# A change to a kernel

A Trainium2 kernel in raw Bass. Each change is traced through the code before it is run; then its result is given, and at the end why.

## The inputs

From the reference program:

~~~python
kernel_name = 'mk_gnn_resnorm_d4_gnn_r8_95ef42'
~~~

The reference program's inputs, by name, type and shape:

~~~text
x: float32 [12500, 128]
src: int32 [200000]
dst: int32 [200000]
edge_weight: float32 [200000]
L1_gnn_W_conv: float32 [128, 128]
L1_gnn_b_conv: float32 [128]
L1_gnn_gate_W: float32 [128, 64]
L1_gnn_gate_b: float32 [64]
L1_gnn_W1: float32 [64, 128, 256]
L1_gnn_b1: float32 [64, 256]
L1_gnn_W2: float32 [64, 256, 128]
L1_gnn_b2: float32 [64, 128]
L1_gnn_bn_gamma: float32 [128]
L1_gnn_bn_beta: float32 [128]
L3_gnn_W1: float32 [128, 128]
L3_gnn_b1: float32 [128]
L3_gnn_W2: float32 [128, 128]
L3_gnn_b2: float32 [128]
L3_gnn_Wres: float32 [128, 128]
L3_gnn_bres: float32 [128]
~~~

## The kernel

This version passes the check below. Parts that the changes do not touch are left out, as marked.

~~~python
from contextlib import ExitStack
import concourse.bass as bass
from concourse import mybir
N, D, E = 12500, 128, 200000
P = 128
NT = -(-N // P)
NPAD = NT * P
TB = 7
NB = NT // TB
BW = TB * P
LASTN = N - (NB - 1) * BW
KC = 4
GE = KC * P
NG = -(-E // GE)
# ... lines 15 to 93 left out
def program(nc, x, src, dst, edge_weight, W_conv, b_conv, gate_W, gate_b, W1e, b1e, W2e, b2e,
            bn_gamma, bn_beta, W1, b1, W2, b2, Wres, bres, out):
    f32, bf16, i32, u32 = mybir.dt.float32, mybir.dt.bfloat16, mybir.dt.int32, mybir.dt.uint32
    f16 = mybir.dt.float16
# ... lines 98 to 100 left out
    with ctx:
# ... lines 102 to 114 left out
        acc = sb("acc", [P, ACC2])
# ... lines 116 to 128 left out
        before = sb("before", [P, P])
# ... lines 130 to 144 left out
        def part(t, at, shape, dt=None):
            n = 1
            for m in shape:
                n *= m
            v = t[:, at:at + (-(-n // 2) if dt in (bf16, f16) else n)]
            if dt is not None:
                v = v.bitcast(dt)
            names = "abcde"[:len(shape)]
            if len(shape) == 1:
                return v
            sizes = {c: m for c, m in zip(names[1:], shape[1:])}
            return v.rearrange(f"p ({' '.join(names)}) -> p {' '.join(names)}", **sizes)
# ... lines 157 to 175 left out
        at0 = 10240 + 5 * NQ
# ... lines 177 to 196 left out
        low_hot = part(acc, ACC2 - LOW * NCOLP // 2, (NCOLP // LANES, LOW, LANES), bf16)
# ... lines 198 to 207 left out
        tile_col = part(shared, 1546, (UQ,))
        assert HIGH * NCOLP // 2 <= 10240 and 1546 + UQ <= NCOL
        tile_row = work[0:1, 3096:3096 + NU2].bitcast(i32)
        pos_t = part(shared, 0, (NCOL,))
        past_key = part(shared, 8192, (NKEY,))
        dst_n, bits_hi, bits_lo = (part(shared, 2048 + n * NCOL, (NCOL,), i32) for n in range(3))
        wide = NT * max(WIDTH)
        stage = part(shared, NCOL, (2, PACK * wide), bf16)
        at0 = NCOL + PACK * wide
        rhs = [part(shared, at0, (2 * wide,), bf16), part(work, 4000, (2 * wide,), bf16)]
        lhs = part(shared, at0 + wide, (2, KC, P), bf16)
        key = part(shared, at0 + wide + KC * P, (NKEY,))
        assert at0 + wide + KC * P + NKEY <= 11392 and 4000 + wide <= 6192
        assert all(CHUNKS_OF[n] * NT * WIDTH[n] <= 2 * wide for n in range(len(SPANS)))
        iota_c = part(work, 2066, (wide,), f16)
        assert wide % 2 == 0 and 2066 + wide // 2 <= 3096
        ring = part(shared, 0, (RING, TB * max(COLS)), bf16)
        at0 = RING * TB * max(COLS) // 2
        x3_two = part(shared, at0, (2, TB, PARTS, D), bf16)
        rest = part(shared, at0 + TB * PARTS * D, (3, D))
        held_more = at0 + TB * PARTS * D + 3 * D
        assert held_more <= 10752
        rows2 = part(shared, 0, (R2, LU * 2, T0W))
        hot2 = part(shared, R2 * LU * 2 * T0W, (2, LU * 2, P))
        assert R2 * LU * 2 * T0W + 2 * LU * 2 * P <= NCOL + PACK * wide
        iota_one = part(work, 2066, (P,))
        acc_rows = acc[:, 0:NT * T0W].rearrange("p (t d) -> p t d", d=T0W)
        ident_b = part(acc, 0, (P,), bf16)
        at0 = P // 2
        edge_cols = part(acc, at0, (3, NCOL), bf16)
        at0 += 3 * NCOL // 2
        cols = part(acc, at0, (2, KC), bf16)
        hot0 = part(acc, at0 + KC, (2, KC, P))
        window0 = part(acc, at0 + KC + 2 * GE, (3, T0W))
        at0 += KC + 2 * GE + 3 * T0W
        bucket_oh = part(acc, at0, (3, KC, NBK), f16)
        at0 += 3 * KC * NBK // 2
        ranked_oh = part(acc, at0, (KC, NBK))
        at0 += KC * NBK
        base_bc = part(acc, at0, (NG,), i32)
        ubase_bc = part(acc, at0 + NG, (NU,), i32)
        at0 += NU
        low_key = part(acc, at0 + NG, (NKEY,))
        assert at0 + NG <= ACC2 - LOW * NCOLP // 2
        at0 += NG + NKEY
        node_lo, node_hi = (part(acc, at0 + n * NG, (NG,)) for n in range(2))
        node_i = part(acc, at0 + 2 * NG, (3, NG), i32)
        at0 += 5 * NG
        before_h, ones_h, ident_h, unit_h = (part(acc, at0 + n * P // 2, (P,), f16) for n in range(4))
        at0 += 4 * P // 2
# ... lines 258 to 263 stand in the diff
        e_at = 0
        def e_part(shape):
            nonlocal e_at
            n = 1
            for m in shape:
                n *= m
            e_at += n
            return part(shared, e_at - n, shape)
        e_rows, e_y = e_part((QUAD, UT, XW)), e_part((QUAD, UT, D))
        e_pair = e_part((QUAD, UT)).bitcast(i32)
        e_w1, e_w2 = e_part((QUAD, DH)), e_part((QUAD, 2, D))
        e_b2, e_bias = e_part((QUAD, D)), e_part((2, 2))
        e_rows_t, e_hid = e_part((2, UROWS)), e_part((2, 2, UROWS))
        assert e_at <= 10752
        blank = small[:, 9:13, :].rearrange("p a t -> p (a t)")[:, 0:3 * T0W]
        flat = lambda a, n: small[:, a:a + n, :].rearrange("p a t -> p (a t)")
        u_one, u_n, u_incl, u_past, u_prod = (small[:, n, 0:NE] for n in (4, 5, 8, 9, 13))
        u_nt = flat(6, 2)[0:NE, 0:P]
        u_col = small[:, 14, 0:14]
        u_quads = small[:, 16, 1:2].bitcast(i32)
        unit_row = flat(10, 6)[0:1, 0:2 * UNITS].bitcast(i32)
        quads = small[0:1, 16, 0:1].bitcast(i32)
        msg = part(work, 0, (SLOTS, KC, D))
        rows0 = part(work, 0, (3, KC, T0W))
        hot, hot_x = part(work, 3072, (3, KC, SW)), part(work, 3072, (KC, WIN))
        held_at = 3072 + 3 * KC * SW
        held = [part(work, held_at + sum(COLS[0:n]), (COLS[n],)) for n in range(BANKS - 1)]
        held.append(part(shared, held_more, (COLS[BANKS - 1],)))
        tile_words = PARTS * D // 2
        in_work = (6192 - held_at) // tile_words
        assert in_work >= TB and held_more + (2 * TB - in_work) * tile_words <= 10752
        spare = [part(work, held_at + n * tile_words, (PARTS, D), bf16) if n < in_work else
                 part(shared, held_more + (n - in_work) * tile_words, (PARTS, D), bf16) for n in range(2 * TB)]
        def x3(b, j):
            if b in (BLOCKS - 4, BLOCKS - 3):
                return spare[(b - (BLOCKS - 4)) * TB + j]
            return x3_two[:, b % 2, j, :, :]
        assert held_at + sum(COLS[0:BANKS - 1]) <= 6192 and held_more + COLS[BANKS - 1] <= 10752
        rel_x = part(work, 6192, (KC,))
        idx_x = part(work, 6196, (KC,), i32)
        b1_rows = work[0:NE, 5376:5376 + DH]
        w_conv_t = part(work, 5376 + DH, (D,))
        gate_w = part(work, 5376 + DH + D, (NE,))
        extra_f = work[0:1, 4656:4656 + NG]
        far_f = work[0:1, 5824:5824 + NG]
        hist_lo = part(work, 2 * TB * T0W, (2, P), f16)
        hist_hi = part(work, 2 * TB * T0W + P, (2, NT), f16)
        assert 2 * TB * T0W + P + NT <= 2066 and 3096 + NU2 <= 4000
        slot = part(work, 0, (7, TB, D))
        slot_w = part(work, 0, (7, BW))
# ... lines 314 to 329 left out
        pp = [ctx.enter_context(nc.psum_tensor(f"pp{n}", [P, 1024], f32)) for n in range(4)]
        win = [pp[0][:, 0:512], pp[0][:, 512:1024]]
        hist = pp[1][:, 512:512 + NT]
# ... lines 333 to 356 left out
        bucket_step, bucket_mm = sem("bucket_step"), sem("bucket_mm")
# ... lines 358 to 369 left out
        z_go, z_cols, z_win, z_taken = (sem(f"extra0_{n}") for n in ("go", "cols", "win", "taken"))
        hot_ready, hist_ready = sem("hot_ready"), sem("hist_ready")
        summed, hist_summed = sem("summed"), sem("hist_summed")
        added = sem("added")
        layer_done = sem("layer_done")
# ... lines 375 to 407 left out
        rows_made_by = lambda b: b + 1 if isinstance(b, int) and b < KEY1 else b + 4
# ... lines 409 to 422 left out
        def after(eng, s, n):
            if not isinstance(n, int) or n > 0:
# ... lines 425 to 475 left out
        def there(g):
            return not isinstance(g, int) or g < NG
# ... lines 478 to 509 left out
        LAST = NG - 1
# ... lines 511 to 541 left out
        def _(sp):
# ... lines 543 to 578 left out
            def load_bases(turn):
                for s in range(SLOTS if not isinstance(turn, int) or turn < TURNS else 1):
                    bases[s] = sp.value_load(base_row[0:1, ds(turn * SLOTS + s, 1)], min_val=0, max_val=N - 1)
            def load_window(g, s, turn):
                after(sp, taken, g - 2)
                sp.dma_start(window0[:, s % 3, :], table0[ds(bases[s], WIN), :]).then_inc(window_in[s % 3], 16)
                if isinstance(g, int) and g < SLOTS:
# ... lines 586 to 609 left out
            def clear_sums(b, layer):
                sp.wait_ge(y_ready, layer * NB + b + 1)
                sp.dma_start(acc[:, ds(b * BW, BW)].rearrange("p (t d) -> p t d", d=D),
                             zeros[:, 0:D].unsqueeze(1).to_broadcast([P, TB, D])).then_inc(cleared, 16)
            def store_table(layer):
# ... lines 615 to 620 left out
                if layer == 1:
                    sp.dma_start(acc[:, NPAD:ACCW], zeros[:, 0:WIN]).then_inc(cleared, 16)
# ... lines 623 to 686 left out
        def _(pool):
# ... lines 688 to 781 left out
            def scatter(g, s, turn):
                if isinstance(g, int):
# ... lines 784 to 804 left out
            pool.memset(acc[:, ZEROED:ACC2], 0.0).then_inc(acc_zero, 1)
# ... lines 806 to 820 left out
            def unit_pairs(u, s, q):
                if isinstance(u, int):
# ... lines 823 to 853 left out
        def _(act):
# ... lines 855 to 927 left out
            def rows_extra(g, j):
                take(act, z_taken)
# ... lines 930 to 999 left out
            def keep_new(b, s, turn):
# ... lines 1001 to 1003 left out
                act.activation(acc[:, ds(b * BW, BW)].rearrange("p (t d) -> p t d", d=D), send_x[:, s, 0, :, 0:D], ACT.Copy).then_inc(c_kept, 1)
# ... lines 1005 to 1022 left out
            def keep_sum(b, s, turn):
                act.wait_ge(k_sum, b + 1)
                act.activation(acc[:, ds(b * BW, BW)], slot_w[:, 4 + s, :], ACT.Copy).then_inc(k_kept, 1)
# ... lines 1026 to 1042 left out
            def store_out(b, s, turn):
                act.wait_ge(x_ready, 3 * NB + b + 1)
                whole = BW if not isinstance(b, int) or b < NB - 1 else BW - P
# ... lines 1046 to 1051 left out
        def _(pe):
# ... lines 1053 to 1077 left out
            for n in range(LOW):
                i = pe.matmul(pp[0][:, 512 + n * HIGH:512 + (n + 1) * HIGH], fold[:, n:n + 1].to_broadcast([P, P]), lane_total,
                              start=True, stop=True)
            i.then_inc(bucket_mm, 1)
            pe.wait_ge(bucket_step, 9)
            pe.transpose(pp[0][0:LOW * HIGH, 640:640 + P], n_units, ident[:, :]).then_inc(bucket_mm, 1)
            pe.wait_ge(bucket_step, 10)
            pe.matmul(pp[0][:, 768:768 + LOW * HIGH], n_units_t, before[0:LOW * HIGH, 0:LOW * HIGH], start=True, stop=True).then_inc(bucket_mm, 1)
            pe.wait_ge(bucket_step, 14)
            pe.wait_ge(rel_down, NQ)
            for n in range(UQ):
                i = pe.matmul(pp[2][0:1, n * P:(n + 1) * P], tile_col[:, n:n + 1], ident[:, :], start=True, stop=True)
            i.then_inc(bucket_mm, 1)
            pe.wait_ge(w_act, 2)
            pe.wait_ge(w_dve, 1)
            pe.matmul(pp[1][:, 512:512 + NE], w_conv_t[:, :], gate_w[:, :], start=True, stop=True)
            pe.matmul(pp[1][:, 512 + NE:512 + 2 * NE], bn_wide[:, 0, :], gate_w[:, :], start=True, stop=True).then_inc(w_pe, 1)
            def spread_rel(cs):
                for k in range(KC):
                    i = pe.matmul(along_ps[:, k * P:(k + 1) * P], cols[:, cs, k:k + 1].to_broadcast([P, P]), ident_b,
                                  start=True, stop=True)
                return i
            def take_rows(ws, hs):
                for k in range(KC):
                    i = pe.matmul(row_at(picked_ps, k), hot0[:, hs, k, :], window0[:, ws, :], start=True, stop=True)
                return i
            def rel_of(g, s):
                pe.wait_ge(cols_ready, g + 1)
                after(pe, hot0_ready, g)
                spread_rel(s % 2).then_inc(spread, 1)
            def rank_in(g, s):
                pe.wait_ge(bucket_hot, g + 1)
                after(pe, rank_read, g)
                after(pe, before_kept, g)
                pe.matmul(ranks, before_h, bucket_oh[:, s % 3, :, :], start=True, stop=False)
                for d in range(1, KC):
                    pe.matmul(ranks[:, d:KC, :], ones_h, bucket_oh[:, s % 3, 0:KC - d, :], start=False, stop=False)
                pe.matmul(ranks, ones_h, seen[:, s % 2, :].unsqueeze(1).to_broadcast([P, KC, NBK]), start=False, stop=False)
                pe.matmul(ranks, unit_h, unit_base_h.unsqueeze(1).to_broadcast([P, KC, NBK]), start=False, stop=True).then_inc(ranked, 1)
            def count_before(g, s):
                pe.matmul(before_ps, ident_h, seen[:, s % 2, :], start=True, stop=False)
                for k in range(KC):
                    i = pe.matmul(before_ps, ident_h, bucket_oh[:, s % 3, k, :], start=False, stop=(k == KC - 1))
                i.then_inc(before_up, 1)
            def take_group(g, s, turn):
                pe.wait_ge(hot0_ready, g + 1)
                pe.wait_ge(window_in[s % 3], 16 * (2 * turn + s // 3 + 1))
                after(pe, weighted, g)
                take_rows(s % 3, s % 2).then_inc(taken, 1)
# ... lines 1127 to 1133 stand in the diff
                for j in range(NS[n]):
                    m = min(hs, NT - j * hs)
                    if j >= REGIONS:
                        pe.wait_ge(evicted, u * SLICES + (EVICTED0 + j - (REGIONS - 1)))
                    elif not isinstance(u, int) or u:
                        pe.wait_ge(evicted, u * SLICES + (EVICTED0 + (NS[n] - 1 - SLICES if j == 0 else 0)))
                    for k in range(CHUNKS_OF[n]):
                        at = (k * NT + j * hs) * w
                        i = pe.matmul(region[(s * NS[n] + j) % REGIONS][:, 0:m * w], lhs[:, s % 2, k, :],
                                      rhs[s % 2][:, at:at + m * w], start=(k == 0), stop=(k == CHUNKS_OF[n] - 1))
                    i.then_inc(sliced, marks(n, j))
            def products0(g, s, turn, n, stored):
                next_of = lambda n: ((s + n) % SLOTS, turn + (s + n) // SLOTS)
                if there(g + 1):
                    rank_in(g + 1, next_of(1)[0])
                    count_before(g + 1, next_of(1)[0])
                    take_group(g + 1, *next_of(1))
                if there(g + 2):
                    rel_of(g + 2, next_of(2)[0])
                if there(g + 1):
                    count_in(g + 1, next_of(1)[0])
                if n is not None:
                    count_units(g, s, turn, n)
            def products_extra(g, j):
                take(pe, z_cols)
                spread_rel(0).then_inc(z_spread, 1)
# ... lines 1160 to 1166 stand in the diff
                pe.wait_ge(s, n)
            rel_of(0, 0)
            pe.wait_ge(bucket_step, 15)
            rank_in(0, 0)
            count_before(0, 0)
            rel_of(1, 1)
            take_group(0, 0, 0)
# ... lines 1174 to 1179 stand in the diff
                for u in range(LU):
                    for j in range(2):
                        m = pe.matmul(row_at(unit_ps[i % 2], u), hot2[:, i % 2, 2 * u + j, :], rows2[:, i % R2, 2 * u + j, :],
                                      start=(j == 0), stop=(j == 1))
                m.then_inc(unit_summed, 1)
            def sums(layer):
                def window(at, rs, of, chunks, width):
                    for k in range(chunks):
                        i = pe.matmul(win[at][:, 0:width], msg[:, rs, k, :], of[:, k, :],
                                      start=(k == 0), stop=(k == chunks - 1))
                    return i
                def products(m):
                    q, at = divmod(m, TB * PARTS)
                    b, c = chunk_at(q)
                    h, part3 = divmod(at, PARTS)
                    n, w = b // NB * BANKS + c, WIDTH[b // NB * BANKS + c]
                    if c == 0 and part3 == 0:
                        pe.wait_ge(low_made, LOW0 + (layer - 1) * TILES + b * TB + h + 1)
                    if at == 0:
                        pe.wait_ge(chunk_in[q % RING], CHUNK0[q % RING] + 16 * ((layer - 1) * (CHUNKS // RING) + q // RING + 1))
                        if b == 0:
                            pe.wait_ge(unit_added, ADDED0 + (layer - 1) * NU)
                        if b == NB:
                            pe.wait_ge(held_made, HELD0 + (layer - 1) * BANKS + c + 1)
                    i = pe.matmul(bank[c][:, 0:COLS[n]].rearrange("p (k w) -> p k w", w=PACK * w), x3(b, h)[:, part3, :],
                                  ring[:, q % RING, 0:TB * COLS[n]].rearrange("p (k h w) -> p k h w", h=TB, w=PACK * w)[:, :, h, :],
                                  start=(b % NB == 0 and at == 0), stop=(b % NB == NB - 1 and at == TB * PARTS - 1))
                    if at == TB * PARTS - 1:
                        i.then_inc(chunk_done, 1)
                for step in range(SPARSE):
                    for m in range(products_by(step), products_by(step + 1)):
                        products(m)
                    pe.wait_ge(msg_in[step % SLOTS], msg_at(layer, step))
                    after(pe, added, (layer - 1) * SPARSE + step - 1)
                    pe.wait_ge(hot_ready, (layer - 1) * SPARSE + step + 1)
                    window(step % 2, step % SLOTS, hot[:, step % 3, :, :], chunks_in(step), SW).then_inc(summed, 1)
                pe.wait_ge(added, layer * SPARSE)
                flag = pe.value_load(any_far[0:1, 0:1], min_val=0, max_val=NT)
                with pe.If(flag > 0):
                    with pe.Fori(0, NG) as g:
                        n = pe.value_load(far_row[0:1, ds(g, 1)], min_val=0, max_val=NT)
                        with pe.If(n > 0):
                            with pe.Fori(0, n):
                                pe.wait_ge(x_hot, 1)
                                pe.sem_clear(x_hot)
                                window(0, 0, hot_x, KC, WIN).then_inc(x_sum, 1)
            sums(1)
            def product1(b, s, turn):
                pe.wait_ge(c_staged, b + 1)
# ... lines 1229 to 1335 left out
        def _(dve):
# ... lines 1337 to 1395 left out
            dve.memset(rel_t[:, LAST * KC + KLAST:NCOL], -1.0)
            dve.memset(rel_t[EREST % P:P, LAST * KC + KLAST - 1:LAST * KC + KLAST], -1.0).then_inc(rel_down, 1)
# ... lines 1398 to 1413 left out
            for to, n, value in ((edge_cols[:, 0, :], NCOL, float(NT)), (low_d, NCOLP, -1.0)):
                dve.memset(to[:, LAST * KC + KLAST:n], value)
                dve.memset(to[EREST % P:P, LAST * KC + KLAST - 1:LAST * KC + KLAST], value)
# ... lines 1417 to 1471 left out
            dve.tensor_copy(n_units_t, pp[0][0:LOW * HIGH, 640:640 + P]).then_inc(bucket_step, 1)
            dve.wait_ge(bucket_mm, 4)
            dve.wait_ge(bucket_step, 9)
            past_ps = pp[0][:, 768:768 + LOW * HIGH]
            dve.tensor_copy(unit_base_h, past_ps[:, 0:NBK])
            dve.tensor_scalar(fill_row[:, NT:NBK], past_ps[0:1, NT:NBK], float(SU), None, ALU.mult)
            dve.tensor_tensor(unit_end, past_ps[:, 0:NT], n_units[:, 0:NT], ALU.add).then_inc(bucket_step, 1)
            dve.wait_ge(bucket_step, 11)
            dve.tensor_scalar(last_row, unit_end, float(SU), -float(SU), ALU.mult, ALU.add).then_inc(bucket_step, 1)
            dve.memset(unit_base_h[:, NT:NBK], float(DUMP // SU))
            dve.wait_ge(bucket_step, 12)
            dve.tensor_scalar(fill_row[:, 0:NT], last_row[0:1, :], 0.0, None, ALU.max)
            for n in range(UQ):
                i = dve.tensor_scalar(past_unit[:, n, :], unit_end, -float(n * P), col[:, 5:6], ALU.add, ALU.is_le)
            i.then_inc(bucket_step, 1)
            assert FILLS_LISTED == 13
            dve.wait_ge(bucket_step, 13)
            dve.tensor_reduce(tile_col, past_unit, AX.X, ALU.add).then_inc(tiles_counted, 1)
            dve.wait_ge(tiles_counted, TILE0 + 1)
            dve.tensor_scalar(tile_col, tile_col, float(T0W), None, ALU.mult).then_inc(bucket_step, 1)
            dve.wait_ge(bucket_mm, 5)
            dve.tensor_copy(tile_row, pp[2][0:1, 0:NU2]).then_inc(bucket_step, 1)
            dve.wait_ge(numbers_in, 16 * NUMBERS_IN)
            dve.tensor_copy(extra_f[:, :], extra_row[:, :])
            dve.tensor_copy(far_f[:, :], far_row)
            dve.tensor_copy(far_base[:, 0:GD], base_row[:, 0:GD])
            dve.tensor_scalar(far_base[:, GD:NG], base_row[:, GD:NG], float(SW), None, ALU.add).then_inc(prep, 1)
            dve.wait_ge(prep, PREP_STEPS + 1)
            dve.tensor_reduce(extra_f[:, 0:1], extra_f[:, :], AX.X, ALU.max)
            dve.tensor_reduce(far_f[:, 0:1], far_f[:, :], AX.X, ALU.max).then_inc(prep, 1)
            dve.wait_ge(prep, PREP_STEPS + 2)
            dve.tensor_copy(any_extra[:, :], extra_f[:, 0:1])
            dve.tensor_copy(any_far[:, :], far_f[:, 0:1]).then_inc(prep, 1)
            dve.wait_ge(consts_made, 10)
            dve.wait_ge(numbers_out, 16 * NUMBERS_OUT)
            dve.wait_ge(src_up, NQ)
            dve.wait_ge(w_up, NQ)
            dve.wait_ge(src_down, NQ)
            dve.wait_ge(rel_down, NQ + 1)
            dve.tensor_tensor(dst_n.rearrange("p (g k) -> p g k", k=KC), rel_t[:, :].rearrange("p (g k) -> p g k", k=KC),
                              base_bc.unsqueeze(2).to_broadcast([P, NG, KC]), ALU.add).then_inc(bits_ready, 1)
            dve.wait_ge(bits_ready, 1)
            for k, c, z, u in ((KC, 0, KC * WHOLE, slice(0, WHOLE)), (2, KC * WHOLE, NKEY, slice(WHOLE, NU))):
                i = dve.tensor_tensor(key[:, c:z].rearrange("p (u k) -> p u k", k=k), dst_n[:, c:z].rearrange("p (u k) -> p u k", k=k),
                                      ubase_bc[:, u].unsqueeze(2).to_broadcast([P, (z - c) // k, k]), ALU.subtract)
            i.then_inc(key_step, 1)
            dve.tensor_scalar(node_i[:, 0, :], base_bc, col[:, 5:6], None, ALU.add)
            dve.tensor_copy(before_h, before[:, :])
            dve.tensor_copy(ones_h, ones[:, :])
# ... lines 1521 to 1526 stand in the diff
            dve.tensor_scalar(node_i[:, 1, :], node_i[:, 0, :], P - 1, None, ALU.bitwise_and)
            dve.tensor_scalar(node_i[:, 2, :], node_i[:, 0, :], shift, None, ALU.arith_shift_right).then_inc(bits_ready, 1)
            dve.wait_ge(bits_ready, 3)
            dve.tensor_copy(node_lo, node_i[:, 1, :])
            dve.tensor_copy(node_hi, node_i[:, 2, :])
            dve.wait_ge(key_step, KEY1 + 1)
            dve.tensor_copy(low_key, bits_lo[:, 0:NKEY])
            for n in range(len(SPANS)):
                of = slice(C0[n], C0[n + 1])
                dve.tensor_scalar(past_key[:, of], key[:, of], float(WIDTH[n]), MASKED, ALU.is_ge, ALU.mult)
                i = dve.scalar_tensor_tensor(key[:, of], bits_hi[:, of], WIDTH[n] / P, key[:, of], ALU.mult, ALU.add)
            i.then_inc(key_step, 1)
            dve.wait_ge(key_step, KEY1 + 2)
            dve.scalar_tensor_tensor(key, past_key, -float(CENTRE), key, ALU.add, ALU.add).then_inc(key_step, 1)
            dve.wait_ge(key_step, KEY1 + 3)
            dve.tensor_scalar(edge_cols[:, 1, :], bits_lo, 1.0, None, ALU.add)
            dve.tensor_copy(edge_cols[:, 2, :], rel_t[:, :])
            dve.tensor_scalar(dst_n, bits_hi, 1.0 / P, None, ALU.mult).then_inc(bits_ready, 1)
            dve.wait_ge(bits_ready, 4)
            dve.scalar_tensor_tensor(src_t[:, :], bits_lo, float(NT), dst_n, ALU.mult, ALU.add).then_inc(bits_ready, 1)
            dve.wait_ge(bits_ready, 5)
            with dve.Fori(1, NB // 2) as i:
                for half in range(2):
                    table0_rows(2 * i + half, half, i)
            dve.wait_ge(weights_in, 9 * 16)
            dve.tensor_copy(bn_wide[:, 0, :], col[:, 0:1].to_broadcast([P, P])).then_inc(w_dve, 1)
            dve.wait_ge(w_pe, 2)
            dve.tensor_copy(w_gcn[:, D:D + NE], pp[1][:, 512:512 + NE])
            dve.tensor_tensor(gateb_bc[:, :], gateb_bc[:, :], pp[1][:, 512 + NE:512 + 2 * NE], ALU.add).then_inc(w_dve, 1)
            def by_node(hs):
                return dve.tensor_scalar(hot0[:, hs, :, :].rearrange("p k e -> p (k e)"), along_ps, col[:, 5:6], 0.0,
                                         ALU.is_equal, ALU.add, accum_out=in_window[:, hs:hs + 1])
            def count_nodes(g, hs, high):
                dve.tensor_scalar(hist_lo[:, hs, :], iota_b[:, :], node_lo[:, ds(g, 1)], None, ALU.is_equal)
                return dve.tensor_scalar(hist_hi[:, hs, :], iota_b[:, 0:NT], high, in_window[:, hs:hs + 1], ALU.is_equal, ALU.mult)
            def columns(g, s):
                after(dve, spread, g - 1)
                dve.tensor_copy(cols[:, s % 2, :], edge_cols[:, 2, ds(g * KC, KC)]).then_inc(cols_ready, 1)
            def buckets_of(g, s):
                after(dve, ranked, g - 1)
                dve.tensor_tensor(bucket_oh[:, s % 3, :, :], iota_b[:, 0:NBK].unsqueeze(1).to_broadcast([P, KC, NBK]),
                                  edge_cols[:, 0, ds(g * KC, KC)].unsqueeze(2).to_broadcast([P, KC, NBK]), ALU.is_equal).then_inc(bucket_hot, 1)
            def nodes_of(g, s):
                dve.wait_ge(spread, g + 1)
                after(dve, taken, g - 1)
                by_node(s % 2).then_inc(hot0_ready, 1)
            def rank_of(g, s):
                dve.wait_ge(ranked, g + 1)
                dve.tensor_tensor(ranked_oh, bucket_oh[:, s % 3, :, :], ranks, ALU.mult).then_inc(rank_read, 1)
            def count_of(g, s):
                after(dve, hist_summed, g - 1)
# ... lines 1578 to 1582 left out
            def unit_hots(u, s, turn, n):
                if not isinstance(u, int) or u > 1:
                    dve.wait_ge(sliced, u * SLICES + (SLICED0 - SLICES))
                chunks, span = CHUNKS_OF[n], NT * WIDTH[n]
                for k in range(chunks):
                    at = u * chunks + (C0[n] - U0[n] * chunks + k)
                    dve.tensor_scalar(lhs[:, s % 2, k, :], iota_b[:, :], low_key[:, ds(at, 1)], None, ALU.is_equal)
                    i = dve.tensor_scalar(rhs[s % 2][:, k * span:(k + 1) * span], iota_c[:, 0:span], key[:, ds(at, 1)], None, ALU.is_equal)
                i.then_inc(unit_hot, 1)
            def compare(g, s, turn, n, stored):
                slot_of = lambda n: (s + n) % SLOTS
                if there(g + 1):
                    nodes_of(g + 1, slot_of(1))
                if there(g + 3):
                    columns(g + 3, slot_of(3))
                if there(g + 2):
                    buckets_of(g + 2, slot_of(2))
                if there(g + 1):
                    rank_of(g + 1, slot_of(1))
                    count_of(g + 1, slot_of(1))
                    row_of(g + 1)
                if n is not None:
                    unit_hots(g, s, turn, n)
            def step(i):
                i.then_inc(z_step, 1)
                take(dve, z_step)
            def begin_extra(g):
                step(dve.tensor_copy(rel_x[:, :], rel_t[:, ds(g * KC, KC)]))
                step(dve.tensor_copy(hi_x, node_hi[:, ds(g, 1)]))
            def compare_extra(g, j):
                step(dve.tensor_scalar(rel_x[:, :], rel_x[:, :], -float(WIN), None, ALU.add))
                dve.sem_inc(z_go, 1)
                step(dve.tensor_scalar(hi_x, hi_x, 1.0, None, ALU.add))
                dve.tensor_copy(cols[:, 0, :], rel_x[:, :]).then_inc(z_cols, 1)
                take(dve, z_spread)
                step(by_node(0))
                step(dve.tensor_scalar(miss_x[:, 0, :], rel_x[:, :], 0.0, float(FAR), ALU.is_lt, ALU.mult))
                step(dve.tensor_scalar(miss_x[:, 1, :], rel_x[:, :], float(WIN), float(FAR), ALU.is_ge, ALU.mult))
                step(dve.tensor_tensor(miss_x[:, 0, :], miss_x[:, 0, :], miss_x[:, 1, :], ALU.add))
                step(dve.tensor_tensor(idx[:, 0, :], miss_x[:, 0, :], pos_t[:, ds(g * KC, KC)], ALU.add))
                count_nodes(g, 0, hi_x).then_inc(z_hot, 1)
                take(dve, z_done)
            columns(0, 0)
            columns(1, 1)
            buckets_of(0, 0)
            buckets_of(1, 1)
            nodes_of(0, 0)
            columns(2, 2)
            rank_of(0, 0)
            count_of(0, 0)
            row_of(0)
            spans(dve, compare)
            extra_windows(dve, compare_extra, begin_extra)
            dve.sem_inc(layer_done, 1)
            dve.memset(acc[:, 0:ZEROED], 0.0)
            dve.tensor_scalar(col[:, 6:7], col[:, 5:6], 1.0, None, ALU.add)
            dve.tensor_scalar(iota_one, iota[:, :], 1.0, None, ALU.add).then_inc(acc_zero, 1)
            dve.tensor_scalar(key, key, MASKED - CENTRE, None, ALU.is_ge).then_inc(key_step, 1)
            dve.wait_ge(key_step, KEY0 + 4)
            dve.scalar_tensor_tensor(rel_t[:, 0:NKEY], rel_t[:, 0:NKEY], float(WIN + FAR), key, ALU.add, ALU.mult).then_inc(key_step, 1)
            dve.wait_ge(key_step, KEY0 + 5)
            dve.tensor_scalar(rel_t[:, NKEY:NCOL], rel_t[:, NKEY:NCOL], float(WIN - SW), None, ALU.add)
            dve.tensor_scalar(rel_t[:, 0:NKEY], rel_t[:, 0:NKEY], -float(FAR), None, ALU.add).then_inc(key_step, 1)
            dve.wait_ge(key_step, KEY0 + 6)
            dve.wait_ge(acc_zero, ZERO0 + 2)
            dve.reciprocal(col[:, 7:8], col[:, 6:7]).then_inc(acc_zero, 1)
            def hots_of(i):
                dve.wait_ge(units_in[i % R2], UNITS0[i % R2] + 16 * (i // R2 + 1))
                dve.wait_ge(unit_summed, SUMMED0 + max(i - 1, 0))
                dve.tensor_tensor(hot2[:, i % 2, :, :], iota_one.unsqueeze(1).to_broadcast([P, LU * 2, P]),
                                  rows2[:, i % R2, :, T0W - 1].unsqueeze(2).to_broadcast([P, LU * 2, P]), ALU.is_equal).then_inc(hot2_ready, 1)
            def add_sums(i):
                _, at = nc.values_load_multi_w_load_instructions(
                    tile_row[0:1, LU * i:LU * (i + 1)], engines=[mybir.EngineType.DVE], min_val=0, max_val=NT * T0W,
                    skip_runtime_bounds_check_because="a unit's tile is a count of at most all the tiles")
                dve.wait_ge(unit_summed, SUMMED0 + i + 1)
                for u in range(LU):
                    dve.wait_ge(bucket_added, BUCKET0 + LU * i + u)
                    dve.tensor_tensor(acc[:, ds(at[u], T0W)], acc[:, ds(at[u], T0W)], row_at(unit_ps[i % 2], u), ALU.add)\
                        .then_inc(bucket_added, 1)
            hots_of(0)
            for i in range(I2):
                if i + 1 < I2:
                    hots_of(i + 1)
                add_sums(i)
            def sums(layer):
                first_window, first_unit, first_tile = ((layer - 1) * n for n in (SPARSE, NU, TILES))
                def make_hot(i):
                    after(dve, summed, first_window + i - 2)
                    for k in range(KC):
                        at = (GD + i) * KC + k
                        j = dve.tensor_scalar(hot[:, i % 3, k, :], iota[:, WIN - SW:WIN], rel_t[:, at:at + 1], None, ALU.is_equal)
                    j.then_inc(hot_ready, 1)
                def add_window(at, base, width):
                    return dve.tensor_tensor(acc[:, ds(base, width)], acc[:, ds(base, width)], win[at][:, 0:width], ALU.add)
                def rest_part(n):
                    b, j, t = n // TB, n % TB, n % NT
                    dve.wait_ge(top_made, TOP0 + first_tile + n + 1)
                    dve.wait_ge(low_made, LOW0 + first_tile + max(n - 2, 0))
                    if layer < 3:
                        i = dve.scalar_tensor_tensor(rest[:, n % 3, :], X[:, t, :], in_scale[:, layer - 1, t:t + 1],
                                                     x3(b, j)[:, 0, :], ALU.mult, ALU.subtract)
                    else:
                        i = dve.tensor_tensor(rest[:, n % 3, :], X[:, t, :], x3(b, j)[:, 0, :], ALU.subtract)
                    i.then_inc(rest_made, 1)
# ... lines 1688 to 1696 left out
                def add_units(u0, u1, windows):
# ... lines 1698 to 1701 left out
                    for u in range(u0, u1):
# ... lines 1703 to 1714 left out
                        dve.tensor_tensor(acc[:, ds(base[u], w)], acc[:, ds(base[u], w)], of[:, at:at + w], ALU.add)\
# ... lines 1716 to 1755 left out
                            dve.tensor_copy(idx_x[:, :], src_t[:, ds(g * KC, KC)]).then_inc(x_idx, 1)
                            dve.tensor_copy(rel_x[:, :], rel_t[:, ds(g * KC, KC)]).then_inc(x_step, 1)
                            dve.wait_ge(x_got, 1)
                            dve.sem_clear(x_got)
                            dve.wait_ge(x_step, 1)
                            dve.sem_clear(x_step)
                            with dve.Fori(0, n) as j:
                                dve.tensor_scalar(rel_x[:, :], rel_x[:, :], -float(WIN), None, ALU.add).then_inc(x_step, 1)
                                dve.wait_ge(x_step, 1)
                                dve.sem_clear(x_step)
                                for k in range(KC):
                                    i = dve.tensor_scalar(hot_x[:, k, :], iota[:, :], rel_x[:, k:k + 1], None, ALU.is_equal)
                                i.then_inc(x_hot, 1)
                                dve.wait_ge(x_sum, 1)
                                dve.sem_clear(x_sum)
                                at = nc.s_assert_within(first + WIN * j, 0, N - 1,
                                                        skip_runtime_bounds_check_because="no window begins beyond the group's last node")
                                add_window(0, at, WIN).then_inc(x_step, 1)
                                dve.wait_ge(x_step, 1)
                                dve.sem_clear(x_step)
                dve.sem_inc(layer_done, 1)
            def moments(layer, y):
                def body(b, s, turn):
                    dve.wait_ge(y_ready, layer * NB + b + 1)
                    for j in range(TB):
                        i = dve.bn_stats(stat[:, s, j, :], slot[:, y + s, j, :])
                    i.then_inc(stat_ready, 1)
                    apart(dve, stat_ready, layer * NB + b + 1)
                    for j in range(TB):
                        i = dve.bn_aggr(mv[:, s, j, :], stat[:, s, j, :])
                    i.then_inc(mv_ready, 1)
                return body
            def normal(layer):
                def body(b, s, turn):
                    dve.wait_ge(sd_ready, layer * NB + b + 1)
                    dve.reciprocal(sd[:, s, :], sd[:, s, :]).then_inc(norm_ready, 1)
                    dve.wait_ge(norm_ready, 2 * (layer * NB + b) + 1)
                    dve.scalar_tensor_tensor(off[:, s, :], mv[:, s, :, 0], -1.0, sd[:, s, :], ALU.mult, ALU.mult).then_inc(norm_ready, 1)
                return body
            dve.wait_ge(bucket_added, BUCKET0 + NU2)
            dve.wait_ge(acc_zero, ZERO0 + 3)
            n_out = small[:, 15, :].bitcast(i32)
            dve.tensor_copy(deg[:, :, 0], acc_rows[:, :, D])
            dve.tensor_scalar(n_out, acc_rows[:, :, D + 1], col[:, 7:8], 0.25, ALU.mult, ALU.add).then_inc(acc_zero, 1)
            dve.wait_ge(acc_zero, ZERO0 + 4)
            dve.tensor_copy(deg[:, :, 1], n_out).then_inc(acc_zero, 1)
            def norms0(b, s, turn):
                dve.wait_ge(evacuated, b + 1)
                dve.tensor_reduce(small[:, 0, tiles(b)], slot[:, 4 + s, :, :], AX.X, ALU.add).then_inc(reduced, 1)
# ... lines 1805 to 1811 stand in the diff
            dve.wait_ge(b_dve, 1)
            dve.tensor_scalar(small[:, 3, :], small[:, 3, :], EPS_DEN, None, ALU.max).then_inc(b_dve, 1)
            dve.wait_ge(b_dve, 2)
            dve.reciprocal(small[:, 4, :], small[:, 3, :]).then_inc(b_dve, 1)
            dve.wait_ge(b_dve, 3)
            dve.scalar_tensor_tensor(small[:, 5, :], small[:, 2, :], -1.0, small[:, 4, :], ALU.add, ALU.mult).then_inc(b_dve, 1)
            dve.wait_ge(b_act, 1)
            dve.tensor_tensor(small[:, 6, :], small[:, 4, :], small[:, 1, :], ALU.mult).then_inc(b_dve, 1)
            dve.wait_ge(b_dve, 5)
            dve.tensor_scalar(small[:, 6, :], small[:, 6, :], EPS_NORM, None, ALU.max).then_inc(b_dve, 1)
            dve.tensor_scalar(small[:, 7, :], count, 1.0, None, ALU.max)
            dve.tensor_scalar(small[:, 9, :], count, 1.0, None, ALU.add).then_inc(b_dve, 1)
            dve.wait_ge(b_dve, 7)
            dve.tensor_scalar(small[:, 13, :], small[:, 6, :], CLIP, None, ALU.min).then_inc(b_dve, 1)
            dve.wait_ge(b_dve, 8)
            dve.tensor_scalar(small[:, 14, :], small[:, 13, :], -1.0, 1.0, ALU.mult, ALU.add).then_inc(b_dve, 1)
            dve.wait_ge(b_dve, 9)
            dve.reciprocal(small[:, 15, :], small[:, 14, :]).then_inc(b_dve, 1)
            dve.wait_ge(b_dve, 10)
            dve.scalar_tensor_tensor(small[:, 11, :], small[:, 13, :], 1.0, small[:, 15, :], ALU.add, ALU.mult).then_inc(b_dve, 1)
            dve.reciprocal(small[:, 16, :], small[:, 6, :]).then_inc(b_dve, 1)
            dve.wait_ge(b_dve, 12)
            dve.tensor_tensor(small[:, 16, :], small[:, 16, :], small[:, 5, :], ALU.mult).then_inc(b_dve, 1)
            dve.wait_ge(b_act, 4)
            dve.wait_ge(b_dve, 13)
            dve.scalar_tensor_tensor(small[:, 17, :], small[:, 12, :], 0.25, small[:, 16, :], ALU.mult, ALU.mult)
            dve.reciprocal(in_scale[:, 0, :], small[:, 8, :])
            dve.reciprocal(in_scale[:, 1, :], small[:, 10, :]).then_inc(b_dve, 1)
            dve.wait_ge(b_dve, 14)
            def residual0(b, s, turn):
                after(dve, x_ready, b - 1)
                for j in range(TB):
                    i = dve.scalar_tensor_tensor(slot[:, s, j, :], acc[:, ds((b * TB + j) * T0W, D)], small[:, 17, ds(b * TB + j, 1)],
                                                 X[:, b * TB + j, :], ALU.mult, ALU.add)
                i.then_inc(y_ready, 1)
                moments(0, 0)(b, s, turn)
            batches(dve, normal(0), residual0, lags=(1, 0))
            sums(1)
            dve.wait_ge(layer_done, 2)
            dve.tensor_scalar(small[:, 0, :], deg[:, :, 1], 1.0, None, ALU.add).then_inc(degree, 1)
            C_BODY, C_LATE = 7, 5
            def stage1(b, s, turn):
                after(dve, c_up, b - 1)
                dve.tensor_copy(slot_w[:, s, :], acc[:, ds(b * BW, BW)]).then_inc(c_staged, 1)
            def route(b, s, turn):
                own = lambda n: dve.wait_ge(c_step, C_BODY * b + n)
                after(dve, sent[s], 16 * 2 * TB * turn)
                after(dve, c_kept, b - 1)
                dve.wait_ge(c_up, b + 1)
# ... lines 1861 to 1998 left out
            def combine(b, s, turn):
# ... lines 2000 to 2002 left out
                for j in range(TB):
                    i = dve.scalar_tensor_tensor(slot[:, 4 + s, j, :], slot[:, 2 * s, j, :], gate[:, b * TB + j, 0:1],
                                                 acc[:, ds((b * TB + j) * P, P)], ALU.mult, ALU.add)
# ... lines 2006 to 2011 left out
            def sum_moments(b, s, turn):
                dve.wait_ge(k_up, b + 1)
                for a in range(2):
                    n = BW // 2 if not isinstance(b, int) or b < NB - 1 or a == 0 else LASTN - BW // 2
# ... lines 2016 to 2036 left out
            def residual1(b, s, turn):
                dve.wait_ge(x_ready, NB + b - 1)
                dve.tensor_tensor(slot[:, s, :, :], acc[:, ds(b * BW, BW)].rearrange("p (t d) -> p t d", d=D),
# ... lines 2040 to 2047 left out
            def stage2(b, s, turn):
                after(dve, d_up, b - 1)
                dve.tensor_copy(slot_w[:, 2 + s, :], acc[:, ds(b * BW, BW)]).then_inc(d_staged, 1)
# ... lines 2051 to 2064 left out
            def stage3(b, s, turn):
                dve.wait_ge(r_xt, b + 1)
                after(dve, r_z, b - 1)
                dve.tensor_tensor(r_h_sb[:, s, :], acc[:, ds(b * BW, BW)], pp[0][:, 0:BW], ALU.add).then_inc(r_h, 1)
# ... lines 2069 to 2092 left out
~~~

## The check

Each version is built for the chip and then run in the instruction-level simulator with its race detector on. The run must end, and the outputs must be finite and agree with the reference within bounds. A version can fail by a data race, a semaphore race, a deadlock, NaN or inf, wrong values, a read of memory that it has not written, or a refusal by the build. The simulator fills memory that was never written with NaN and refuses most reads of bytes that still belong to an earlier tile.

## Change 1, to the kernel above

~~~diff
--- before.py
+++ after.py
@@ -258,6 +258,8 @@
         seen = part(acc, at0, (2, NBK), f16)
         unit_base_h = part(acc, at0 + NBK, (NBK + 1,), f16)[:, 0:NBK]
         at0 += NBK + -(-NBK // 2)
+        none_h = part(acc, at0, (NT,), f16)
+        at0 += NT // 2
         in_window = part(acc, at0, (2,))
         hi_x, miss_x = part(acc, at0 + 2, (1,)), part(acc, at0 + 4, (2, KC))
         assert at0 + 4 + 2 * KC <= NPAD
@@ -1127,7 +1129,7 @@
             def count_in(g, s):
                 pe.wait_ge(hist_ready, g + 1)
                 pe.matmul(hist, hist_lo[:, s % 2, :], hist_hi[:, s % 2, :], start=(isinstance(g, int) and g == 0),
-                          stop=(isinstance(g, int) and g == LAST)).then_inc(hist_summed, 1)
+                          stop=False).then_inc(hist_summed, 1)
             def count_units(u, s, turn, n):
                 hs, w = HS[n], WIDTH[n]
                 pe.wait_ge(unit_hot, HOT0 + u + 1)
@@ -1160,7 +1162,7 @@
                 take(pe, z_hot)
                 take(pe, z_win)
                 take_rows(0, 0)
-                pe.matmul(hist, hist_lo[:, 0, :], hist_hi[:, 0, :], start=False, stop=True).then_inc(z_taken, 1)
+                pe.matmul(hist, hist_lo[:, 0, :], hist_hi[:, 0, :], start=False, stop=False).then_inc(z_taken, 1)
             pe.wait_ge(consts_made, 10)
             pe.wait_ge(w_dve, 2)
             for s, n in ((rel_down, NQ), (src_down, NQ), (w_down, NQ)):
@@ -1174,6 +1176,7 @@
             count_in(0, 0)
             spans(pe, products0)
             extra_windows(pe, products_extra)
+            pe.matmul(hist, ident_h, none_h, start=False, stop=True).then_inc(hist_summed, 1)
             for i in range(I2):
                 pe.wait_ge(hot2_ready, HOT20 + i + 1)
                 pe.wait_ge(bucket_added, BUCKET0 + max(LU * (i - 1), 0))
@@ -1521,6 +1524,7 @@
             dve.tensor_copy(ident_h, ident[:, :])
             dve.tensor_scalar(unit_h, ident[:, :], float(SU), None, ALU.mult)
             dve.memset(seen[:, 0, :], 0.0)
+            dve.memset(none_h, 0.0)
             dve.tensor_scalar(bits_lo, src_t[:, :], P - 1, None, ALU.bitwise_and)
             dve.tensor_scalar(bits_hi, src_t[:, :], -P, None, ALU.bitwise_and).then_inc(bits_ready, 1)
             dve.wait_ge(bits_ready, 2)
@@ -1805,7 +1809,7 @@
             batches(dve, norms0)
             dve.wait_ge(acc_zero, ZERO0 + 5)
             dve.wait_ge(reduced, NB)
-            dve.wait_ge(hist_summed, NG)
+            dve.wait_ge(hist_summed, NG + 1)
             den, count = deg[:, :, 0], hist
             dve.tensor_scalar(small[:, 2, :], den, 0.0, 2.0, ALU.is_ge, ALU.mult)
             dve.scalar_tensor_tensor(small[:, 3, :], den, -1.0, den, ALU.mult, ALU.max).then_inc(b_dve, 1)
~~~

### Trace

1. Hunks in order.
   - Layout: `none_h`, f16 `(NT,)`, in `acc` before `in_window`; `at0` grows by NT // 2 and moves `in_window`, `hi_x`, `miss_x`.
   - `count_in`: `stop` always False; bank `hist` = `pp[1][:, 512:512 + NT]`.
   - `products_extra`: its `hist` matmul gets `stop=False`.
   - PE after `extra_windows(pe, products_extra)`: new matmul of `ident_h` by `none_h` into `hist`, incrementing `hist_summed`.
   - DVE: `dve.memset(none_h, 0.0)` beside the `seen` memset.
   - DVE: the wait on `hist_summed` goes from NG to NG + 1.

2. Layout in numbers. NT = ceil(12500/128) = 98, so `none_h` takes 98/2 = 49 fp32 words per partition, which matches `at0 += NT // 2`. NPAD is 12544, and the assert asks `at0 + 4 + 2 * KC <= NPAD`. NBK, NU and NKEY are set in omitted lines, so the total cannot be formed exactly. The growth is only 196 bytes. No overlap between neighbours follows: `unit_base_h` ends within its ceil(NBK/2) words plus the spare, then comes `none_h`, then `in_window`.

3. Is `none_h` written before it is read? The memset stands after `ident_h` and `unit_h` and before `bits_lo`/`bits_hi`, whose second instruction increments `bits_ready`. Later DVE waits, such as `dve.wait_ge(bits_ready, 2)`, follow it. PE reads it only after all NG = 391 groups, each waiting on a later DVE increment such as `hist_ready`. The first read is covered.

4. Operand rules. The stationary `ident_h` is [128,128] f16 and the moving `none_h` is [128,98] f16; the output is [128,98] fp32 in one bank at word 512. Both operands lie in SBUF. This is legal.

5. Accumulation. Group 0 has `start=True`. Groups 1, 195 and 390 have `start=False, stop=False`, as do the extra products, and the closing matmul adds zero with `stop=True`. By the Trainium skill's PSUM page `last_mm` has no effect on the chip. The sum in `hist` is unchanged, provided the group is closed before DVE reads it.

6. Counts. `count_in` increments `hist_summed` once per g = 0..390, giving 391, and the new matmul makes 392 = NG + 1. DVE's `after(dve, hist_summed, g - 1)` at g = 2 waits for 1 and at g = 390 for 389, so it is unaffected. The final wait for 392 can be met, because the new matmul needs no wait of its own. No deadlock arises here, and the read of `count` comes after the last write.

7. Who overwrites `ident_h` and `none_h`? Both are in `acc` below NPAD. After its own `extra_windows(dve, compare_extra, begin_extra)`, DVE runs `dve.sem_inc(layer_done, 1)` and then `dve.memset(acc[:, 0:ZEROED], 0.0)`. Pool runs `pool.memset(acc[:, ZEROED:ACC2], 0.0)`. The two memsets together cover all of `acc` up to ACC2, so one of them writes these bytes. ZEROED is in an omitted line, and Pool's preceding waits are omitted too.

8. Is the new read ordered before that memset? The printed DVE queue has no wait between `extra_windows` and the memset. Anything DVE waited for from PE earlier, whether `z_spread` or `hist_summed` up to NG - 2, is produced by PE instructions before the new matmul. PE and DVE are independent queues. With no extra windows, DVE can leave group 390 and begin the memset while PE is still about to issue the closing matmul.

9. Could another wait close it? The increment that signals the new read is `hist_summed` reaching NG + 1, and its only printed waiter is `dve.wait_ge(hist_summed, NG + 1)` after `batches(dve, norms0)`, long after the memset. Later PE increments, `unit_summed`, come after PE's wait on `hot2_ready`. DVE makes `hot2_ready` in `hots_of`, which stands after the memset, so these cannot order it either. If Pool's share held the bytes, Pool could likewise gain no order from a PE increment made before the matmul.

10. Was the old code exposed in the same way? The removed-from-last matmul in `count_in` reads `hist_lo` and `hist_hi`, which lie in `work`, outside the memset. The new one is the only PE read of `acc` constants after `extra_windows`. The product stays zero if both operands are zeroed mid-read, so the values would probably survive; the conflict is between an SBUF write and an unordered SBUF read.

11. Weighing. Layout, first write, operand legality, accumulation and counts close. The open fault is PE's read of `ident_h`/`none_h` against the clearing of `acc`. It exists in the ordering graph on every schedule, and a race detector should report it before any output is compared. The remaining doubt is the omitted lines around `extra_windows` and Pool's memset. The forecast is a data race.

Verdict before the run: it fails with a data race (chance of passing: 8 in 100).

### Result

The version failed with a data race.

~~~text
RaceCondition: Single-core race (core 0)
READ(acc) without proper synchronization with prior op WRITE(acc) which is Pool instruction #1606, but this READ is only synchronized with Pool instructions through #22.
Prior Instruction I-4456 :  PL Memset wait:S[layer_done]>=1 out=[dt.float32@acc_set+8000:[[12870, 128], [1, 4870]]] mode=Const constant=0  update:S[bucket_step]++1
Current Instruction I-29939 :  PE Matmult out=[dt.float32@pp1_set+512:[[1024, 128], [1, 98]]] in=[dt.float16@acc_set+17634:[[25740, 128], [1, 98]], dt.float16@acc_set+17080:[[25740, 128], [1, 128]]] start_tensor_calc=False stop_tensor_calc=True tile_size=(128, 128) tile_position=(0, 0)  update:S[hist_summed]++1
~~~

## Trying a fix

Steps 8 and 9 found it. ZEROED is 8000: Pool's memset I-4456 clears words 8000 to 12869, holding `ident_h` (17080 / 2 = 8540) and `none_h` (8817), read by I-29939. DVE's memset stops below both. Pool needs the closing matmul's `hist_summed` increment.

~~~diff
--- before.py
+++ after.py
@@ -805,4 +805,5 @@
             extra_windows(pool, scatter_extra)
             pool.wait_ge(layer_done, 1)
+            pool.wait_ge(hist_summed, NG + 1)
             pool.memset(acc[:, ZEROED:ACC2], 0.0).then_inc(acc_zero, 1)
             pool.iota(pair_id, [[NPAD, 2], [1, NT]], base=0, channel_multiplier=NT,
~~~

Count NG + 1 is reached only by the closing matmul, so Pool clears both operands after that read. DVE's later additions to `acc` follow through `acc_zero`. PE reaches the matmul without needing Pool's memset, so no cycle appears. No space or count changes. The remaining risk is an omitted reuse of `hist_summed` or a second fault hidden by this race; both look unlikely. Chance of passing: 88 in 100.

The patched version passed the check.

The run confirms that making Pool wait for the closing matmul's increment removes the race and builds no deadlock; the patched version was not run on a chip. The patch cures the fault for the check and keeps every hunk of the change. By the printed lines, the same wait on DVE, before `dve.sem_inc(layer_done, 1)`, should also order the clear.

## Why change 1 failed

The rule that decides is the race detector's: a read and another engine's write of the same bytes must be ordered. The Trainium skill's architecture page agrees that engines run in parallel unless a semaphore orders them. Before the change the last `hist` matmul read `hist_lo` and `hist_hi`, which lie in `work`, so nothing on PE read the cleared bytes this late.

Here the overwrite puts zeros on `none_h`, already zero, and finite zeros on `ident_h`. The product is zero either way, so a chip's result should survive (not run).

On a chip. Only the checker objects to this; by the code and the pages no harm to the result on a chip follows (not run).

The trace in hindsight. The decision came in steps 7 to 9: the operands lie in `acc`, which is cleared after `extra_windows`, and nothing before the clear waits for the new matmul. Step 8 argued through the DVE memset, and step 9 kept Pool as the alternative. The message settles that doubt in favour of Pool, whose wait was `layer_done>=1`.

Steps 2 and 7 rested on left-out lines. The message now shows that `none_h` fills words 8817 to 8865, so the left side of the layout assert is 8866 + 4 + 8 = 8878, below 12544. The recounts of 49 words, 391 groups and 392 increments hold, and the patched version's run bears out that the count of 392 is reached.

To carry over. When a change adds an instruction that reads a buffer another engine later writes, check that the write, or the signal releasing it, comes only after a wait on an increment that cannot arrive before the read has completed, such as the new instruction's own.
